# Reordering of the routed, shared and front-projection work on the scalar and tensor engines in the ROUTE and EXPERTS phases

A Trainium2 kernel in raw Bass, reviewed for correctness before it was run.

## The reference

~~~python
import numpy as np
import jax
import jax.numpy as jnp
def _softmax(x, axis=-1):
    return jax.nn.softmax(x, axis=axis)
def _gelu(x):
    return jax.nn.gelu(x, approximate=True)
def _silu(x):
    return jax.nn.silu(x)
def _sigmoid(x):
    return jax.nn.sigmoid(x)
def _layernorm(x, axis=-1, eps=1e-05):
    m = jnp.mean(x, axis=axis, keepdims=True)
    v = jnp.var(x, axis=axis, keepdims=True)
    return (x - m) / jnp.sqrt(v + eps)
def _scatter_add(tgt, idx, src, axis=0):
    return tgt.at[idx].add(src)
def _segment_sum(src, seg, n):
    return jax.ops.segment_sum(src, seg, n)
kernel_name = 'mk_prb_d1_jaxref_r4_83fe86'
def setup_inputs(seed: int=0):
    np.random.seed(seed)
    _w = jnp.asarray
    def _L0_attn_setup():
        import jax, jax.numpy as jnp
        import numpy as np
        D_MODEL = 256
        N_HEADS = 16
        HEAD_DIM = D_MODEL // N_HEADS
        EPS = 1e-05
        def _layernorm(x, g, b):
            mu = jnp.mean(x, axis=-1, keepdims=True)
            var = jnp.mean(jnp.square(x - mu), axis=-1, keepdims=True)
            return (x - mu) * jax.lax.rsqrt(var + EPS) * g + b
        def _gdn(x, Wq, Wk, Wv, Wb, Wg, Wo, bo):
            B, S, D = x.shape
            H, Dh = (N_HEADS, HEAD_DIM)
            q = (x @ Wq).reshape(B, S, H, Dh) * Dh ** (-0.5)
            k = (x @ Wk).reshape(B, S, H, Dh)
            k = k / (jnp.linalg.norm(k, axis=-1, keepdims=True) + 1e-06)
            v = (x @ Wv).reshape(B, S, H, Dh)
            beta = jax.nn.sigmoid(x @ Wb)
            g = jax.nn.sigmoid(x @ Wg)
            qt = jnp.moveaxis(q, 1, 0)
            kt = jnp.moveaxis(k, 1, 0)
            vt = jnp.moveaxis(v, 1, 0)
            bt = jnp.moveaxis(beta, 1, 0)
            gt = jnp.moveaxis(g, 1, 0)
            S0 = jnp.zeros((B, H, Dh, Dh), x.dtype)
            def step(Sst, inp):
                q_t, k_t, v_t, b_t, g_t = inp
                Sst = Sst * g_t[..., None, None]
                kS = jnp.einsum('bhk,bhkv->bhv', k_t, Sst)
                Sst = Sst + b_t[..., None, None] * jnp.einsum('bhk,bhv->bhkv', k_t, v_t - kS)
                o_t = jnp.einsum('bhk,bhkv->bhv', q_t, Sst)
                return (Sst, o_t)
            _, out = jax.lax.scan(step, S0, (qt, kt, vt, bt, gt))
            out = jnp.moveaxis(out, 0, 1).reshape(B, S, D)
            return out @ Wo + bo
        key = jax.random.key(seed)
        ks = jax.random.split(key, 16)
        B, S, D = (4, 512, D_MODEL)
        s = 0.02
        inp = {'x': jax.random.normal(ks[0], (B, S, D), dtype=jnp.float32), 'Wq': jax.random.normal(ks[1], (D, D), jnp.float32) * s, 'Wk': jax.random.normal(ks[2], (D, D), jnp.float32) * s, 'Wv': jax.random.normal(ks[3], (D, D), jnp.float32) * s, 'Wb': jax.random.normal(ks[4], (D, N_HEADS), jnp.float32) * s, 'Wg': jax.random.normal(ks[5], (D, N_HEADS), jnp.float32) * s, 'Wo': jax.random.normal(ks[6], (D, D), jnp.float32) * s, 'bo': jnp.zeros((D,), jnp.float32), 'ln1_g': jnp.ones((D,), jnp.float32), 'ln1_b': jnp.zeros((D,), jnp.float32), 'ln2_g': jnp.ones((D,), jnp.float32), 'ln2_b': jnp.zeros((D,), jnp.float32), 'w1': jax.random.normal(ks[7], (D, 4 * D), jnp.float32) * s, 'b1': jnp.zeros((4 * D,), jnp.float32), 'w2': jax.random.normal(ks[8], (4 * D, D), jnp.float32) * s, 'b2': jnp.zeros((D,), jnp.float32)}
        return inp
    _L0_attn_in = _L0_attn_setup()
    def _L0_ffn_setup():
        import jax, jax.numpy as jnp
        import numpy as np
        B, S, D = (1, 512, 256)
        E, K, F = (64, 8, 192)
        SF = 192
        C = 128
        ROUTED_SCALE = 1.0
        def _moe_forward(x, router_w, w_gate, w_up, w_down, ws_gate_up, ws_down):
            T = x.shape[0]
            logits = x.astype(jnp.float32) @ router_w.T
            probs = jax.nn.softmax(logits, axis=-1)
            topk_w, topk_ids = jax.lax.top_k(probs, K)
            topk_w = topk_w / jnp.sum(topk_w, axis=-1, keepdims=True)
            topk_w = topk_w.astype(x.dtype)
            N = T * K
            flat_e = topk_ids.reshape(-1)
            flat_w = topk_w.reshape(-1)
            tok = jnp.arange(N) // K
            onehot = flat_e[:, None] == jnp.arange(E)[None, :]
            pos = jnp.cumsum(onehot, axis=0)[jnp.arange(N), flat_e] - 1
            valid = pos < C
            idx = jnp.where(valid, flat_e * C + pos, E * C)
            x_buf = jnp.zeros((E * C + 1, x.shape[1]), x.dtype).at[idx].set(x[tok])
            xb = x_buf[:E * C].reshape(E, C, -1)
            g = jnp.einsum('ecd,edf->ecf', xb, w_gate)
            u = jnp.einsum('ecd,edf->ecf', xb, w_up)
            h = jax.nn.silu(g) * u
            y = jnp.einsum('ecf,efd->ecd', h, w_down).reshape(E * C, -1)
            safe = jnp.where(valid, idx, 0)
            contrib = y[safe] * (flat_w * valid.astype(flat_w.dtype))[:, None]
            routed = jax.ops.segment_sum(contrib, tok, num_segments=T)
            routed = routed * ROUTED_SCALE
            gu = x @ ws_gate_up
            sg, su = (gu[:, :SF], gu[:, SF:])
            shared = jax.nn.silu(sg) * su @ ws_down
            return routed + shared
        key = jax.random.key(seed)
        ks = jax.random.split(key, 7)
        w = 0.02
        return {'hidden_states': jax.random.normal(ks[0], (B, S, D), jnp.float32), 'router_w': jax.random.normal(ks[1], (E, D), jnp.float32) * w, 'w_gate': jax.random.normal(ks[2], (E, D, F), jnp.float32) * w, 'w_up': jax.random.normal(ks[3], (E, D, F), jnp.float32) * w, 'w_down': jax.random.normal(ks[4], (E, F, D), jnp.float32) * w, 'ws_gate_up': jax.random.normal(ks[5], (D, 2 * SF), jnp.float32) * w, 'ws_down': jax.random.normal(ks[6], (SF, D), jnp.float32) * w}
    _L0_ffn_in = _L0_ffn_setup()
    _d = {'L0_attn_x': _L0_attn_in['x'], 'L0_attn_Wq': _L0_attn_in['Wq'], 'L0_attn_Wk': _L0_attn_in['Wk'], 'L0_attn_Wv': _L0_attn_in['Wv'], 'L0_attn_Wb': _L0_attn_in['Wb'], 'L0_attn_Wg': _L0_attn_in['Wg'], 'L0_attn_Wo': _L0_attn_in['Wo'], 'L0_attn_bo': _L0_attn_in['bo'], 'L0_attn_ln1_g': _L0_attn_in['ln1_g'], 'L0_attn_ln1_b': _L0_attn_in['ln1_b'], 'L0_attn_ln2_g': _L0_attn_in['ln2_g'], 'L0_attn_ln2_b': _L0_attn_in['ln2_b'], 'L0_attn_w1': _L0_attn_in['w1'], 'L0_attn_b1': _L0_attn_in['b1'], 'L0_attn_w2': _L0_attn_in['w2'], 'L0_attn_b2': _L0_attn_in['b2'], 'L0_ffn_router_w': _L0_ffn_in['router_w'], 'L0_ffn_w_gate': _L0_ffn_in['w_gate'], 'L0_ffn_w_up': _L0_ffn_in['w_up'], 'L0_ffn_w_down': _L0_ffn_in['w_down'], 'L0_ffn_ws_gate_up': _L0_ffn_in['ws_gate_up'], 'L0_ffn_ws_down': _L0_ffn_in['ws_down']}
    _x0 = _d['L0_attn_x']
    _d['L0_attn_x'] = jax.random.normal(jax.random.fold_in(jax.random.key(seed), 1), (16, 512, 256), dtype=_x0.dtype)
    del _x0
    return _d
def reference(L0_attn_x, L0_attn_Wq, L0_attn_Wk, L0_attn_Wv, L0_attn_Wb, L0_attn_Wg, L0_attn_Wo, L0_attn_bo, L0_attn_ln1_g, L0_attn_ln1_b, L0_attn_ln2_g, L0_attn_ln2_b, L0_attn_w1, L0_attn_b1, L0_attn_w2, L0_attn_b2, L0_ffn_router_w, L0_ffn_w_gate, L0_ffn_w_up, L0_ffn_w_down, L0_ffn_ws_gate_up, L0_ffn_ws_down):
    def _L0_attn_ref(x, Wq, Wk, Wv, Wb, Wg, Wo, bo, ln1_g, ln1_b, ln2_g, ln2_b, w1, b1, w2, b2):
        import jax, jax.numpy as jnp
        import numpy as np
        D_MODEL = 256
        N_HEADS = 16
        HEAD_DIM = D_MODEL // N_HEADS
        EPS = 1e-05
        def _layernorm(x, g, b):
            mu = jnp.mean(x, axis=-1, keepdims=True)
            var = jnp.mean(jnp.square(x - mu), axis=-1, keepdims=True)
            return (x - mu) * jax.lax.rsqrt(var + EPS) * g + b
        def _gdn(x, Wq, Wk, Wv, Wb, Wg, Wo, bo):
            B, S, D = x.shape
            H, Dh = (N_HEADS, HEAD_DIM)
            q = (x @ Wq).reshape(B, S, H, Dh) * Dh ** (-0.5)
            k = (x @ Wk).reshape(B, S, H, Dh)
            k = k / (jnp.linalg.norm(k, axis=-1, keepdims=True) + 1e-06)
            v = (x @ Wv).reshape(B, S, H, Dh)
            beta = jax.nn.sigmoid(x @ Wb)
            g = jax.nn.sigmoid(x @ Wg)
            qt = jnp.moveaxis(q, 1, 0)
            kt = jnp.moveaxis(k, 1, 0)
            vt = jnp.moveaxis(v, 1, 0)
            bt = jnp.moveaxis(beta, 1, 0)
            gt = jnp.moveaxis(g, 1, 0)
            S0 = jnp.zeros((B, H, Dh, Dh), x.dtype)
            def step(Sst, inp):
                q_t, k_t, v_t, b_t, g_t = inp
                Sst = Sst * g_t[..., None, None]
                kS = jnp.einsum('bhk,bhkv->bhv', k_t, Sst)
                Sst = Sst + b_t[..., None, None] * jnp.einsum('bhk,bhv->bhkv', k_t, v_t - kS)
                o_t = jnp.einsum('bhk,bhkv->bhv', q_t, Sst)
                return (Sst, o_t)
            _, out = jax.lax.scan(step, S0, (qt, kt, vt, bt, gt))
            out = jnp.moveaxis(out, 0, 1).reshape(B, S, D)
            return out @ Wo + bo
        x = x + _gdn(_layernorm(x, ln1_g, ln1_b), Wq, Wk, Wv, Wb, Wg, Wo, bo)
        h = _layernorm(x, ln2_g, ln2_b)
        h = jax.nn.gelu(h @ w1 + b1, approximate=False) @ w2 + b2
        return x + h
    def _L0_ffn_ref(hidden_states, router_w, w_gate, w_up, w_down, ws_gate_up, ws_down):
        import jax, jax.numpy as jnp
        import numpy as np
        B, S, D = (1, 512, 256)
        E, K, F = (64, 8, 192)
        SF = 192
        C = 128
        ROUTED_SCALE = 1.0
        def _moe_forward(x, router_w, w_gate, w_up, w_down, ws_gate_up, ws_down):
            T = x.shape[0]
            logits = x.astype(jnp.float32) @ router_w.T
            probs = jax.nn.softmax(logits, axis=-1)
            topk_w, topk_ids = jax.lax.top_k(probs, K)
            topk_w = topk_w / jnp.sum(topk_w, axis=-1, keepdims=True)
            topk_w = topk_w.astype(x.dtype)
            N = T * K
            flat_e = topk_ids.reshape(-1)
            flat_w = topk_w.reshape(-1)
            tok = jnp.arange(N) // K
            onehot = flat_e[:, None] == jnp.arange(E)[None, :]
            pos = jnp.cumsum(onehot, axis=0)[jnp.arange(N), flat_e] - 1
            valid = pos < C
            idx = jnp.where(valid, flat_e * C + pos, E * C)
            x_buf = jnp.zeros((E * C + 1, x.shape[1]), x.dtype).at[idx].set(x[tok])
            xb = x_buf[:E * C].reshape(E, C, -1)
            g = jnp.einsum('ecd,edf->ecf', xb, w_gate)
            u = jnp.einsum('ecd,edf->ecf', xb, w_up)
            h = jax.nn.silu(g) * u
            y = jnp.einsum('ecf,efd->ecd', h, w_down).reshape(E * C, -1)
            safe = jnp.where(valid, idx, 0)
            contrib = y[safe] * (flat_w * valid.astype(flat_w.dtype))[:, None]
            routed = jax.ops.segment_sum(contrib, tok, num_segments=T)
            routed = routed * ROUTED_SCALE
            gu = x @ ws_gate_up
            sg, su = (gu[:, :SF], gu[:, SF:])
            shared = jax.nn.silu(sg) * su @ ws_down
            return routed + shared
        b, s, d = hidden_states.shape
        x = hidden_states.reshape(-1, d)
        out = _moe_forward(x, router_w, w_gate, w_up, w_down, ws_gate_up, ws_down)
        return out.reshape(b, s, d)
    x = L0_attn_x
    xn = _layernorm(x, axis=-1)
    x = x + _L0_attn_ref(xn, L0_attn_Wq, L0_attn_Wk, L0_attn_Wv, L0_attn_Wb, L0_attn_Wg, L0_attn_Wo, L0_attn_bo, L0_attn_ln1_g, L0_attn_ln1_b, L0_attn_ln2_g, L0_attn_ln2_b, L0_attn_w1, L0_attn_b1, L0_attn_w2, L0_attn_b2) + _L0_ffn_ref(xn, L0_ffn_router_w, L0_ffn_w_gate, L0_ffn_w_up, L0_ffn_w_down, L0_ffn_ws_gate_up, L0_ffn_ws_down)
    return x
_drawn_inputs = setup_inputs
def setup_inputs(seed=0):
    import zlib
    import numpy as np
    out = dict(_drawn_inputs(seed))
    spreads = {'L0_attn_bo': (0.0, 0.8),
     'L0_attn_ln1_g': (1.0, 0.6),
     'L0_attn_ln1_b': (0.0, 0.8),
     'L0_attn_ln2_g': (1.0, 0.6),
     'L0_attn_ln2_b': (0.0, 2.0),
     'L0_attn_b1': (0.0, 2.0),
     'L0_attn_b2': (0.0, 0.8)}
    factors = {'L0_attn_Wq': 8.0,
     'L0_attn_Wk': 8.0,
     'L0_attn_Wv': 8.0,
     'L0_attn_Wb': 8.0,
     'L0_attn_Wg': 8.0,
     'L0_attn_Wo': 8.0,
     'L0_ffn_router_w': 8.0,
     'L0_ffn_w_gate': 8.0,
     'L0_ffn_w_up': 8.0,
     'L0_ffn_w_down': 8.0,
     'L0_ffn_ws_gate_up': 7.717,
     'L0_ffn_ws_down': 7.734,
     'L0_attn_w1': 3.545,
     'L0_attn_w2': 2.684}
    for name, (base, spread) in spreads.items():
        noise = np.random.default_rng([zlib.crc32(name.encode()), seed]).standard_normal(out[name].shape)
        drawn = base * np.exp(spread * noise) if base else spread * noise
        out[name] = jnp.asarray(drawn.astype(out[name].dtype))
    for name, factor in factors.items():
        out[name] = (out[name] * factor).astype(out[name].dtype)
    return out
~~~

## The kernel before

This version passed the check below.

Parts that the change does not touch are left out, as marked.

~~~python
from contextlib import ExitStack
import concourse.bass as bass
from concourse import mybir
ALU = mybir.AluOpType
ACT = mybir.ActivationFunctionType
AX = mybir.AxisListType
F32 = mybir.dt.float32
BF16 = mybir.dt.bfloat16
I32 = mybir.dt.int32
P = 128
B, T, D = 16, 512, 256
H, DH = 16, 16
DC = D // P
BLK = 64
NBLK = T // BLK
ST = 8
NB2 = B // 2
NT = NBLK * NB2
E, K, CAP = 64, 8, 128
F = 192
FH = F // 2
M = 4 * D
MC = M // P
TOK = B * T
XW = D + E
EPS = 1e-5
AHEAD = 2
RT = 4
S2 = DH * DH
ROUTE, EXPERTS, BACK2, BACK2_LATE, BACK1 = range(5)
PHASES = [(ROUTE, 0, 2), (EXPERTS, 2, 2), (BACK2, 4, 2), (BACK2_LATE, 6, 1), (BACK1, 7, 1)]
FST = 2 * 16
WLD = 10 * 16
BUF = 2
def layer(nc, x, Wq, Wk, Wv, Wb, Wg, Wo, bo, ln1_g, ln1_b, ln2_g, ln2_b, w1, b1, w2, b2,
          router_wT, w_gate, w_up, w_down, ws_gate_up, ws_down, out):
    ctx = ExitStack()
    with ctx:
        def sb(name, shape, dt=F32):
            return ctx.enter_context(nc.sbuf_tensor(name, shape, dt))
        def sem(name):
            return ctx.enter_context(nc.semaphore(name))
        qkv_d = nc.dram_tensor("qkv_d", (NBLK, B, 6, P, BLK), F32, kind="Internal").ap()
        gat_d = nc.dram_tensor("gat_d", (NBLK, B, 2, H, BLK), F32, kind="Internal").ap()
        o_d = nc.dram_tensor("o_d", (NBLK, B, 2, P, BLK), F32, kind="Internal").ap()
        xw_d = nc.dram_tensor("xw_d", (TOK + P, XW), F32, kind="Internal").ap()
        acc_d = nc.dram_tensor("acc_d", (TOK + P, D), F32, kind="Internal").ap()
        cum_d = nc.dram_tensor("cum_d", (E, BLK + TOK), F32, kind="Internal").ap()
# ... lines 49 to 90 left out
        S = [sb(f"S{h}", [P, ST, 2, S2]) for h in range(BUF)]
# ... lines 92 to 95 left out
        HS = ST // 2
# ... lines 97 to 104 left out
        REG = 12288
# ... lines 106 to 131 left out
        CW = BLK + 1
# ... lines 133 to 147 left out
        EW = RT * (2 * DC * F + 2 * D)
        EX = EW + BUF * RT * (XW + D)
# ... lines 150 to 167 left out
        bank = [ctx.enter_context(nc.psum_tensor(f"bank{i}", [P, 512], F32)) for i in range(8)]
        FT, FQ, FV, TB, LG, G0, G1, YB = bank
        FRONT = (FT, FQ, FV)
# ... lines 171 to 225 left out
        UNITS_R = NT
# ... lines 227 to 255 left out
        def _(sp):
# ... lines 257 to 339 left out
            for phase, kb0, nb in PHASES:
# ... lines 341 to 378 left out
                with sp.Fori(0, nb) as kb:
# ... lines 380 to 384 left out
                    with sp.Fori(0, NB2 // 2) as jj:
                        for h in range(2):
                            I = iteration(kb0, kb, jj, h)
# ... lines 388 to 437 left out
        def _(pool):
# ... lines 439 to 526 left out
            for phase, kb0, nb in PHASES:
# ... lines 528 to 534 left out
                def body(kb, jj, h, last=False, last2=False):
                    I = iteration(kb0, kb, jj, h)
# ... lines 537 to 571 left out
        def _(dve):
# ... lines 573 to 621 left out
            GUB = [None]
# ... lines 623 to 663 left out
            OUTB = (YB, LG)
# ... lines 665 to 741 left out
            for phase, kb0, nb in PHASES:
                if phase == EXPERTS:
                    slots()
                if phase == BACK2:
                    dve.wait_ge(mlp_bias, 1)
                    v.tensor_tensor(b1_s[:, :], TB[:, 0:MC], b1_in[:, :], ALU.add).then_inc(mlp_bias, 1)
                def body(kb, jj, h, ready, last2=False):
                    I = iteration(kb0, kb, jj, h)
                    j = jj * 2 + h
                    n = kb * NB2 + j
                    dve.wait_ge(pool_staged, I + 1)
                    dve.wait_ge(act_staged, I + 1)
                    dve.wait_ge(prod_done, I * 2)
                    ready[1] = (rec_done, I * 2 + 2)
                    if phase in (BACK2, BACK2_LATE):
                        m = n + (0 if phase == BACK2 else 2 * NB2)
                        c, rs, half, use, loads = m * 2, (0, 1), h, m, m >> 1
                    elif phase == BACK1:
                        c, rs, half, use, loads = j + (6 * NB2 - h), (h,), 0, jj + 24, jj + 13
                    for s in range(ST):
                        step(I, h, s, ready)
                        if s == 1 and not last2:
                            norms(I + 2, h, 0)
                        if s == 6 and not last2:
                            norms(I + 2, h, 1)
                        if s == 3 and phase == EXPERTS:
                            stage_values(dve, v, I + 1, 1 - h)
                            stage_keys(dve, v, I + 1, 1 - h)
                        if phase in (ROUTE, EXPERTS):
                            q = n * RT + (0 if phase == ROUTE else UNITS_R)
                            r = {2: 0, 4: 1, 5: 2, 6: 3}.get(s)
                            if r is not None:
                                product(q + r, r)
                            if phase == ROUTE and s == 7:
                                top8(I)
                                top8_weights(I, h)
                        else:
                            first = 2 if phase == BACK1 else 0
                            if s == first:
                                for r in rs:
                                    back_x1(c + r, r, half)
                            if s == first + 1:
                                for r in rs:
                                    back_rstd(c + r, r)
                            if s == 6 and len(rs) == 2:
                                back_sum(c, 0, OUTB[0], half, use, loads)
                            if s == 7:
                                back_sum(c + rs[-1], rs[-1], OUTB[rs[-1]], half, use, loads)
                def pair(kb, jj, last=False):
                    ready = [None, None]
                    body(kb, jj, 0, ready, last)
                    body(kb, jj, 1, ready, last)
                    relink()
                with dve.Fori(0, nb) as kb:
                    if phase != BACK1:
                        with dve.Fori(0, NB2 // 2) as jj:
                            pair(kb, jj)
                    else:
                        with dve.Fori(0, NB2 // 2 - 1) as jj:
                            pair(kb, jj)
                        pair(kb, NB2 // 2 - 1, last=True)
            with dve.Fori(0, NB2 // 4) as jj:
                for m in range(2):
                    c = (jj * 2 + m) * 2 + 7 * NB2
                    for r in range(2):
                        back_x1(c + r, r, 1 - m)
                    for r in range(2):
                        back_rstd(c + r, r)
                    for r in range(2):
                        back_sum(c + r, r, OUTB[r], 1 - m, jj * 2 + (28 + m), jj + (12 if m == 0 else 18 - r))
                relink()
        @block.scalar
        def _(act):
            a_ = nc.scalar
            act.sem_inc(gelu_done, 1)
            act.wait_ge(raw_ld, 16 * 9)
            for c in range(DC):
                a_.activation(wqkvg[:, c, :], wraw[:, c, :], ACT.Copy, scale=lncol[:, 0, c:c + 1]).then_inc(w_scaled, 1)
            act.wait_ge(bias_mm, 1)
            a_.activation(bqkv[:, 0:2], FT[:, 0:2], ACT.Copy, scale=DH ** -0.5).then_inc(bias_done, 1)
            a_.activation(bqkv[:, 2:6], FT[:, 2:6], ACT.Copy).then_inc(bias_done, 1)
            a_.activation(bqkv[0:2 * H, 6:7], FT[0:2 * H, 6:7], ACT.Copy).then_inc(bias_done, 1)
            act.wait_ge(stats_done, 2)
            act.wait_ge(bias_done, 3)
            def front_norm(f, i, behind=0):
                act.wait_ge(xt_ld[i], (f >> 1) * 16 + 16)
                if behind is not None:
                    act.wait_ge(fT_done, f - behind)
                a_.activation(xa[i], xt[i], ACT.Identity, scale=sA[:, bass.ds(f, 1)],
                              bias=bA[:, bass.ds(f, 1)]).then_inc(xa_ready, 1)
            def front_evac(f, i, banks, behind=0):
                act.wait_ge(fT_done, f + 1)
                act.wait_ge(qkv_done, f - behind)
                a_.activation(xaT[i].rearrange("p c t -> p (c t)"), banks[0][:, 0:DC * P], ACT.Copy).then_inc(xaT_ready, 1)
            def front_out(f, i, banks):
                act.wait_ge(qkv_done, f + 1)
                act.wait_ge(f_stored[i], (f >> 1) * FST)
                for m in range(3):
                    for hg in range(2):
                        n = m * 2 + hg
                        src = banks[1][:, n * P:(n + 1) * P] if n < 4 else banks[2][:, (n - 4) * P:(n - 3) * P]
                        a_.activation(stg[i][:, :, n, :], src.rearrange("p (b t) -> p b t", b=2), ACT.Identity,
                                      bias=bqkv[:, n:n + 1], scale=DH ** -0.5 if m == 0 else 1.0)
                a_.activation(gst[i], banks[2][0:2 * H, 2 * P:3 * P], ACT.Sigmoid, bias=bqkv[0:2 * H, 6:7]).then_inc(stg_ready, 1)
            def stage_squares(L):
                par, t0 = lookup(L)
                act.wait_ge(win_ld, ((L >> 3) + 1) * WLD)
                act.wait_ge(n2_ready, L)
                for s in range(2):
                    last = a_.activation(sq[:, :, :].rearrange("p (t s) d -> p t s d", s=2)[:, :, s],
                                         win[1][:, par, s, :, bass.ds(t0, ST)].rearrange("p d t -> p t d"), ACT.Square)
                last.then_inc(sq_ready, 1)
            def stage(L, h):
                par, t0 = lookup(L)
                act.wait_ge(win_ld, ((L >> 3) + 1) * WLD)
                act.wait_ge(prod_done, L * 2)
                act.wait_ge(rec_done, L * 2)
                for s in range(2):
                    a_.activation(qs[h][:, :, s, :], win[0][:, par, s, :, bass.ds(t0, ST)].rearrange("p d t -> p t d"),
                                  ACT.Copy)
                a_.activation(g8[h][:, :, :], gwin[:, par, :, 1, bass.ds(t0, ST)].rearrange("p s t -> p t s"),
                              ACT.Copy).then_inc(act_staged, 1)
            def route_norm(I, n, h):
                act.wait_ge(x4_ld[h], (I >> 1) * 32 + 32)
                act.wait_ge(r_stored[h], (I >> 1) * 64)
                for r in range(RT):
                    tile = n + n // NB2 * ((RT - 1) * NB2) + r * NB2
                    a_.activation(xw[h][:, r, 0:D], x4[h][:, r, :], ACT.Identity, scale=rstd[:, bass.ds(tile, 1)],
                                  bias=nmr[:, bass.ds(tile, 1)]).then_inc(xn_ready, 1)
            def unit_evac(q):
                act.wait_ge(t_done, q + 1)
                act.wait_ge(gu_done, q)
                a_.activation(gT[:, :, :].rearrange("p c t -> p (c t)"), TB[:, 0:DC * P], ACT.Copy).then_inc(gT_ready, 1)
            def unit_silu(q, r):
                act.wait_ge(gu_done, q + 1)
                act.wait_ge(h_ready, q + 1)
                a_.activation(sgu[:, :], (G0, G1)[r % 2][0:FH, 0:2 * P], ACT.Silu).then_inc(sg_ready, 1)
            def route_out(q, r, h):
                act.wait_ge(y_done, q + 1)
                a_.activation(acc4[h][:, r, :], YB[:, 0:D], ACT.Copy).then_inc(acc_ready, 1)
            def expert_out(e, r, h):
                act.wait_ge(y_done, e + (UNITS_R + 1))
                a_.activation(yw[h][r], YB[:, 0:D], ACT.Copy, scale=xg[h][r][:, bass.ds(e + D, 1)]).then_inc(yw_ready, 1)
            front_norm(0, 0, None)
            front_norm(1, 1, None)
            front_evac(0, 0, FRONT0[0])
            for lo, hi in ((0, NB2 // 2 + 2), (NB2 // 2 + 2, AHEAD * NB2 // 2 - 1)):
                with act.Fori(lo, hi) as m:
                    for i in range(2):
                        f = m * 2 + i
                        front_norm(f + 2, i, 1)
                        front_evac(f + 1, 1 - i, FRONT0[1 - i], 1)
                        front_out(f, i, FRONT0[i])
                if lo == 0:
                    stage_squares(0)
                    stage(0, 0)
                    stage_squares(1)
            f = AHEAD * NB2 - 1
            front_evac(f, 1, FRONT0[1], 1)
            front_out(f - 1, 0, FRONT0[0])
            front_out(f, 1, FRONT0[1])
            act.wait_ge(stats_done, 4)
            def back_sqrt(c, r):
                act.wait_ge(ve_ready, c + 1)
                a_.activation(sd_b[:, r:r + 1], ve_b[:, r:r + 1], ACT.Sqrt).then_inc(sd_ready, 1)
            def back_norm(c, r):
                act.wait_ge(nb_ready, c + 1)
                a_.activation(hb[r], x1[r], ACT.Identity, scale=rs_b[:, r:r + 1], bias=nb_b[:, r:r + 1]).then_inc(hb_ready, 1)
            def back_evac(c, r):
                act.wait_ge(hT_done, c + 1)
                a_.activation(hT[r].rearrange("p c t -> p (c t)"), (TB, LG)[r][:, D:2 * D], ACT.Copy).then_inc(hT_ready, 1)
            def back_gelu(c, r, half):
                act.wait_ge(rows_free, 1)
                act.wait_ge(mid_done, c * 2 + (half + 1))
                for i in range(MC // 2):
                    m = half * (MC // 2) + i
                    last = a_.activation(mid[r][:, m, :], (G0, G1)[half][:, i * P:(i + 1) * P], ACT.Gelu, bias=b1_s[:, m:m + 1])
                last.then_inc(gelu_done, 1)
            for phase, kb0, nb in PHASES:
                if phase == ROUTE:
                    route_norm(0, 0, 0)
                if phase == BACK2:
                    act.wait_ge(mlp_bias, 2)
                    for c in range(DC):
                        a_.activation(w1_s[:, c, :], w1_s[:, c, :], ACT.Copy, scale=lncol[:, 2, c:c + 1]).then_inc(mlp_w, 1)
                def body(kb, jj, h, last=False, last2=False):
                    I = iteration(kb0, kb, jj, h)
                    j = jj * 2 + h
                    n = kb * NB2 + j
                    f = I + AHEAD * NB2
                    if not last2 and phase >= BACK2:
                        stage_squares(I + 2)
                    if phase in (ROUTE, EXPERTS):
                        q = n * RT + (0 if phase == ROUTE else UNITS_R)
                        unit_evac(q)
                        front_norm(f, h)
                        stage_squares(I + 2)
                        unit_silu(q, 0)
                        unit_evac(q + 1)
                        front_evac(f, h, FRONT)
                        unit_silu(q + 1, 1)
                        front_out(f, h, FRONT)
                        stage(I + 1, 1 - h)
                        unit_evac(q + 2)
                        if phase == EXPERTS:
                            expert_out(n * RT, 0, h)
                        else:
                            route_out(q, 0, h)
                        unit_silu(q + 2, 2)
                        unit_evac(q + 3)
                        if phase == EXPERTS:
                            expert_out(n * RT + 1, 1, h)
                        else:
                            route_out(q + 1, 1, h)
                        unit_silu(q + 3, 3)
                        if phase == ROUTE:
                            route_norm(I + 1, (I + 1) % (2 * NB2), 1 - h)
                        if phase == EXPERTS:
                            expert_out(n * RT + 2, 2, h)
                            expert_out(n * RT + 3, 3, h)
                        else:
                            route_out(q + 2, 2, h)
                            act.wait_ge(lg_done, I + 1)
                            act.wait_ge(w_ready, I)
                            a_.activation(lg.rearrange("p r e -> p (r e)"), LG[:, 0:RT * E], ACT.Copy).then_inc(lg_copied, 1)
                            route_out(q + 3, 3, h)
                            act.wait_ge(negm_ready, I + 1)
                            for r in range(RT):
                                x_ = a_.activation(ex[:, r, :], lg[:, r, :], ACT.Exp, bias=negm[:, r:r + 1])
                            x_.then_inc(e_ready, 1)
                            act.wait_ge(mt_done, I + 1)
                            for r in range(RT):
                                x_ = a_.activation(maskT_v[:, j, kb, r],
                                                   LG[0:E, r * P:(r + 1) * P].rearrange("e (b t) -> e b t", b=2), ACT.Copy)
                            x_.then_inc(mT_ready, 1)
                        return
                    if phase == BACK1:
                        c, rs = j + (6 * NB2 - h), (h,)
                    else:
                        c, rs = n * 2 + (0 if phase == BACK2 else 4 * NB2), (0, 1)
                    if phase == BACK2:
                        front_norm(f, h)
                        front_evac(f, h, FRONT)
                    def between():
                        if phase == BACK2:
                            front_out(f, h, FRONT)
                        if not last:
                            stage(I + 1, 1 - h)
                    back_act(c, rs, between)
                def back_act(c, rs, between):
                    for r in rs:
                        back_sqrt(c + r, r)
                    for r in rs:
                        back_norm(c + r, r)
                    for r in rs:
                        back_evac(c + r, r)
                    if between is not None:
                        between()
                    for r in rs:
                        for half in range(2):
                            back_gelu(c + r, r, half)
                with act.Fori(0, nb) as kb:
                    if phase != BACK1:
                        with act.Fori(0, NB2 // 2) as jj:
                            body(kb, jj, 0)
                            body(kb, jj, 1)
                    else:
                        with act.Fori(0, NB2 // 2 - 1) as jj:
                            body(kb, jj, 0)
                            body(kb, jj, 1)
                        body(kb, NB2 // 2 - 1, 0, last2=True)
                        body(kb, NB2 // 2 - 1, 1, last=True, last2=True)
            with act.Fori(0, NB2 // 2) as i:
                back_act(i * 2 + 7 * NB2, (0, 1), None)
        @block.tensor
        def _(pe):
            mm = nc.tensor.matmul
            pe.wait_ge(consts, 5)
            pe.wait_ge(raw_ld, 16 * 9)
            for i in range(7):
                n = P if i < 6 else 2 * H
                for c in range(DC):
                    last = mm(FT[0:n, i:i + 1], wraw[:, c, i * P:i * P + n], lncol[:, 1, c:c + 1], start=(c == 0), stop=(c == DC - 1))
            last.then_inc(bias_mm, 1)
            pe.wait_ge(w_scaled, DC)
            pe.wait_ge(bias_done, 3)
            pe.wait_ge(const_ld, 16 * 7)
            def front_T(f, h, banks=FRONT, behind=0):
                pe.wait_ge(xa_ready, f + 1)
                pe.wait_ge(xaT_ready, f - behind)
                for c in range(DC):
                    last = nc.tensor.transpose(banks[0][:, c * P:(c + 1) * P], xa[h][:, c * P:(c + 1) * P], ident[:, :])
                last.then_inc(fT_done, 1)
            def front_mm(f, h, banks=FRONT, behind=0):
                pe.wait_ge(xaT_ready, f + 1)
                pe.wait_ge(stg_ready, f - behind)
                for i in range(7):
                    n = P if i < 6 else 2 * H
                    dst = banks[1][:, i * P:(i + 1) * P] if i < 4 else banks[2][0:n, (i - 4) * P:(i - 3) * P]
                    for c in range(DC):
                        last = mm(dst, wqkvg[:, c, i * P:i * P + n], xaT[h][:, c, :], start=(c == 0), stop=(c == DC - 1))
                last.then_inc(qkv_done, 1)
            def unit_T(q, src):
                pe.wait_ge(gT_ready, q)
                for c in range(DC):
                    last = nc.tensor.transpose(TB[:, c * P:(c + 1) * P], src[:, c * P:(c + 1) * P], ident[:, :])
                last.then_inc(t_done, 1)
            def unit_gu(q, r, wg, wu):
                pe.wait_ge(h_ready, q)
                bk = (G0, G1)[r % 2]
                for i in range(4):
                    w = wg if i < 2 else wu
                    for c in range(DC):
                        last = mm(bk[0:FH, i * P:(i + 1) * P], w[:, c, (i % 2) * FH:(i % 2 + 1) * FH], gT[:, c, :],
                                  start=(c == 0), stop=(c == DC - 1))
                last.then_inc(gu_done, 1)
            def unit_y(q, wd, bias, tokens):
                pe.wait_ge(h_ready, q + 2)
                for c in range(2):
                    last = mm(YB[:, 0:D], hg_s[:, c, :], wd[:, c, :], start=(c == 0), stop=(c == 1 and bias is None))
                if bias is not None:
                    mm(YB[:, 0:D], ones[0:1, :], bias, start=False, stop=False)
                    last = mm(YB[:, 0:D], ident[:, :], tokens, start=False, stop=True)
                last.then_inc(y_done, 1)
            front_T(0, 0, FRONT0[0])
            front_T(1, 1, FRONT0[1], 1)
            front_mm(0, 0, FRONT0[0])
            with pe.Fori(0, AHEAD * NB2 // 2 - 1) as m:
                for i in range(2):
                    f = m * 2 + i + 2
                    front_T(f, i, FRONT0[i], 1)
                    front_mm(f - 1, 1 - i, FRONT0[1 - i], 1)
            front_mm(AHEAD * NB2 - 1, 1, FRONT0[1], 1)
            def route_T(h, q, r):
                pe.wait_ge(xn_ready, q + 1)
                unit_T(q, xw[h][:, r, :])
            def route_gu(I, q, r):
                pe.wait_ge(gT_ready, q + 1)
                if r == 0:
                    pe.wait_ge(mT_ready, I)
                for c in range(DC):
                    last = mm(LG[:, r * E:(r + 1) * E], gT[:, c, :], rw_s[:, c, :], start=(c == 0), stop=(c == DC - 1))
                if r == RT - 1:
                    last.then_inc(lg_done, 1)
                unit_gu(q, r, wsgu_s[:, :, 0:F], wsgu_s[:, :, F:2 * F])
            def route_y(q, r, h):
                pe.wait_ge(acc_ready, q)
                unit_y(q, wsd_s[:, :, :], b2_s[0:1, :], x4[h][:, r, :])
            def expert_T(n, q, r, h):
                pe.wait_ge(g_ld[h][r], (n >> 1) * 16 + 16)
                unit_T(q, xg[h][r])
            def expert_gu(n, q, r):
                pe.wait_ge(gT_ready, q + 1)
                pe.wait_ge(ew_ld[r], n * 48 + 48)
                unit_gu(q, r, ew_g[r], ew_u[r])
            def expert_y(e, r):
                pe.wait_ge(yw_ready, e)
                unit_y(e + UNITS_R, ew_d[r], None, None)
            def back_attn(c, r, half, use):
                pe.wait_ge(bk_ld[half][r], use * 48 + 48)
                if r == 1:
                    pe.wait_ge(fin_ready, c - 1)
                bk = (TB, LG)[r]
                for g in range(2):
                    mm(bk[:, 0:D], oT[half][r][:, g].rearrange("p b t -> p (b t)"), wo_s[:, g, :], start=(g == 0), stop=False)
                mm(bk[:, 0:D], ones[0:1, :], bo_s[0:1, :], start=False, stop=True).then_inc(at_done, 1)
            def back_T(c, r):
                pe.wait_ge(hb_ready, c + 1)
                for i in range(DC):
                    last = nc.tensor.transpose((TB, LG)[r][:, D + i * P:D + (i + 1) * P], hb[r][:, i * P:(i + 1) * P], ident[:, :])
                last.then_inc(hT_done, 1)
            def back_mid(c, r, half):
                if half == 0:
                    pe.wait_ge(hT_ready, c + 1)
                pe.wait_ge(gelu_done, c * 2 + half)
                for i in range(MC // 2):
                    m = half * (MC // 2) + i
                    for k in range(DC):
                        last = mm((G0, G1)[half][:, i * P:(i + 1) * P], w1_s[:, k, m * P:(m + 1) * P], hT[r][:, k, :],
                                  start=(k == 0), stop=(k == DC - 1))
                last.then_inc(mid_done, 1)
            def back_out(c, r):
                pe.wait_ge(gelu_done, c * 2 + 3)
                pe.wait_ge(mlp_ld, 32)
                if r == 0:
                    pe.wait_ge(fin_ready, c)
                for m in range(MC):
                    mm((YB, LG)[r][:, 0:D], mid[r][:, m, :], w2_s[:, m, :], start=(m == 0), stop=False)
                mm((YB, LG)[r][:, 0:D], ident[:, :], x1[r], start=False, stop=True).then_inc(out_done, 1)
            def back_mlp(c, rs):
                for r in rs:
                    back_T(c + r, r)
                back_mid(c + rs[0], rs[0], 0)
                back_mid(c + rs[0], rs[0], 1)
                if len(rs) == 2:
                    back_mid(c + 1, 1, 0)
                    back_out(c, 0)
                    back_mid(c + 1, 1, 1)
                back_out(c + rs[-1], rs[-1])
            for phase, kb0, nb in PHASES:
                if phase == EXPERTS:
                    pe.wait_ge(mT_ready, 2 * NB2)
                    with pe.Fori(0, E // RT // 2) as i:
                        for a in range(2):
                            pe.wait_ge(onh_ready, i * 2 + (a + 1))
                            pe.wait_ge(slot_used, i * 2 + a)
                            for r in range(RT):
                                last = mm((LG, TB)[a][:, r * CW:(r + 1) * CW], onh[a][:, r, :], diff[a][:, r, :], start=True, stop=True)
                            last.then_inc(slot_mm, 1)
                    pe.wait_ge(slot_used, E // RT + 1)
                    pe.wait_ge(acc_ready, NT)
                if phase == BACK2:
                    pe.wait_ge(h_ready, NT + E + 1)
                    pe.wait_ge(yw_ready, E)
                    pe.wait_ge(mlp_ld, 16)
                    for m in range(MC):
                        for c in range(DC):
                            last = mm(TB[:, m:m + 1], w1_s[:, c, m * P:(m + 1) * P], lncol[:, 3, c:c + 1],
                                      start=(c == 0), stop=(c == DC - 1))
                    last.then_inc(mlp_bias, 1)
                    pe.wait_ge(mlp_bias, 2)
                    pe.wait_ge(mlp_w, DC)
                with pe.Fori(0, nb) as kb:
                    with pe.Fori(0, NB2 // 2) as jj:
                        for h in range(2):
                            I = iteration(kb0, kb, jj, h)
                            j = jj * 2 + h
                            n = kb * NB2 + j
                            f = I + AHEAD * NB2
                            if phase == ROUTE:
                                q = n * RT
                                route_T(h, q, 0)
                                route_gu(I, q, 0)
                                route_T(h, q + 1, 1)
                                front_T(f, h)
                                route_gu(I, q + 1, 1)
                                front_mm(f, h)
                                route_y(q, 0, h)
                                route_T(h, q + 2, 2)
                                route_gu(I, q + 2, 2)
                                route_y(q + 1, 1, h)
                                route_T(h, q + 3, 3)
                                route_gu(I, q + 3, 3)
                                route_y(q + 2, 2, h)
                                route_y(q + 3, 3, h)
                                pe.wait_ge(mask_ready, I + 1)
                                pe.wait_ge(lg_copied, I + 1)
                                pe.sem_inc(passed, 1)
                                for r in range(RT):
                                    last = nc.tensor.transpose(LG[0:E, r * P:(r + 1) * P], mk[:, r, :], ident[:, :])
                                last.then_inc(mt_done, 1)
                            elif phase == EXPERTS:
                                q = n * RT + UNITS_R
                                expert_T(n, q, 0, h)
                                expert_gu(n, q, 0)
                                expert_T(n, q + 1, 1, h)
                                front_T(f, h)
                                expert_gu(n, q + 1, 1)
                                front_mm(f, h)
                                expert_y(n * RT, 0)
                                expert_T(n, q + 2, 2, h)
                                expert_gu(n, q + 2, 2)
                                expert_y(n * RT + 1, 1)
                                expert_T(n, q + 3, 3, h)
                                expert_gu(n, q + 3, 3)
                                expert_y(n * RT + 2, 2)
                                expert_y(n * RT + 3, 3)
                            else:
                                if phase == BACK1:
                                    c, rs, half, use = j + (6 * NB2 - h), (h,), 0, jj + 13
                                else:
                                    m = n + (0 if phase == BACK2 else 2 * NB2)
                                    c, rs, half, use = m * 2, (0, 1), h, m >> 1
                                for r in rs:
                                    back_attn(c + r, r, half, use)
                                if phase == BACK2:
                                    front_T(f, h)
                                    front_mm(f, h)
                                back_mlp(c, rs)
            with pe.Fori(0, NB2 // 4) as jj:
                for m in range(2):
                    c = (jj * 2 + m) * 2 + 7 * NB2
                    for r in range(2):
                        back_attn(c + r, r, 1 - m, jj + (12 if m == 0 else 18 - r))
                    back_mlp(c, (0, 1))
_INS = ['L0_attn_x', 'L0_attn_Wq', 'L0_attn_Wk', 'L0_attn_Wv', 'L0_attn_Wb', 'L0_attn_Wg', 'L0_attn_Wo', 'L0_attn_bo',
        'L0_attn_ln1_g', 'L0_attn_ln1_b', 'L0_attn_ln2_g', 'L0_attn_ln2_b', 'L0_attn_w1', 'L0_attn_b1', 'L0_attn_w2',
        'L0_attn_b2', 'L0_ffn_router_w', 'L0_ffn_w_gate', 'L0_ffn_w_up', 'L0_ffn_w_down', 'L0_ffn_ws_gate_up',
        'L0_ffn_ws_down']
def kernel(**inputs):
    import numpy as _np
    import concourse.bacc as _bacc
    from concourse import mybir as _mybir
    from concourse.bass_utils import run_bass_kernel_spmd as _run
    nc = _bacc.Bacc("TRN2", target_bir_lowering=False, num_devices=1)
    arrays, args = {}, []
    for name in _INS:
        a = _np.asarray(inputs[name])
        if name == 'L0_ffn_router_w':
            a = a.T
        a = _np.ascontiguousarray(a)
        arrays[f"in_{name}"] = a
        args.append(nc.dram_tensor(f"in_{name}", a.shape, _mybir.dt.from_np(a.dtype), kind="ExternalInput").ap())
    out = nc.dram_tensor("out_0", (B, T, D), _mybir.dt.float32, kind="ExternalOutput").ap()
    layer(nc, *args, out)
    r = _run(nc, [arrays], core_ids=[0])
    return r.results[0]["out_0"]
~~~

## The change

The change deepens the software pipeline of the four MoE units handled in each iteration. On the tensor engine the third unit's transpose moves ahead of `front_mm`, and its gate/up matmuls move ahead of the first unit's down projection. On the scalar engine the PSUM evacuations and SiLUs of the third and fourth units move earlier, while `stage` and the output copies move later. The aim is to keep the tensor engine supplied with ready transposed activations, with no new buffers or semaphores.

~~~diff
--- before.py
+++ after.py
@@ -939,22 +939,22 @@
                         unit_silu(q, 0)
                         unit_evac(q + 1)
                         front_evac(f, h, FRONT)
                         unit_silu(q + 1, 1)
+                        unit_evac(q + 2)
                         front_out(f, h, FRONT)
-                        stage(I + 1, 1 - h)
-                        unit_evac(q + 2)
+                        unit_silu(q + 2, 2)
+                        unit_evac(q + 3)
                         if phase == EXPERTS:
                             expert_out(n * RT, 0, h)
                         else:
                             route_out(q, 0, h)
-                        unit_silu(q + 2, 2)
-                        unit_evac(q + 3)
+                        unit_silu(q + 3, 3)
+                        stage(I + 1, 1 - h)
                         if phase == EXPERTS:
                             expert_out(n * RT + 1, 1, h)
                         else:
                             route_out(q + 1, 1, h)
-                        unit_silu(q + 3, 3)
                         if phase == ROUTE:
                             route_norm(I + 1, (I + 1) % (2 * NB2), 1 - h)
                         if phase == EXPERTS:
                             expert_out(n * RT + 2, 2, h)
@@ -1174,12 +1174,12 @@
                                 route_gu(I, q, 0)
                                 route_T(h, q + 1, 1)
                                 front_T(f, h)
                                 route_gu(I, q + 1, 1)
+                                route_T(h, q + 2, 2)
                                 front_mm(f, h)
+                                route_gu(I, q + 2, 2)
                                 route_y(q, 0, h)
-                                route_T(h, q + 2, 2)
-                                route_gu(I, q + 2, 2)
                                 route_y(q + 1, 1, h)
                                 route_T(h, q + 3, 3)
                                 route_gu(I, q + 3, 3)
                                 route_y(q + 2, 2, h)
@@ -1196,12 +1196,12 @@
                                 expert_gu(n, q, 0)
                                 expert_T(n, q + 1, 1, h)
                                 front_T(f, h)
                                 expert_gu(n, q + 1, 1)
+                                expert_T(n, q + 2, 2, h)
                                 front_mm(f, h)
+                                expert_gu(n, q + 2, 2)
                                 expert_y(n * RT, 0)
-                                expert_T(n, q + 2, 2, h)
-                                expert_gu(n, q + 2, 2)
                                 expert_y(n * RT + 1, 1)
                                 expert_T(n, q + 3, 3, h)
                                 expert_gu(n, q + 3, 3)
                                 expert_y(n * RT + 2, 2)
~~~

## The check

The check is the build for the chip, then a run in the instruction-level simulator with its race detector on. The run must end, and the outputs must be finite and agree with the reference within bounds. The ways it can end:

A. it passes
B. a data race: two accesses to the same memory (SBUF, PSUM or DRAM) that nothing orders, a PSUM bank conflict among them
C. a semaphore race: a wait that different increments can meet, or an increment or clear that is not ordered with a wait and can change what the wait sees
D. deadlock or hang: instructions wait on each other for ever, whether the build finds the cycle, the simulator stops, or the run times out
E. NaN or inf turns up in an output or on the way
F. wrong values: finite, but they differ from the reference by more than the check allows
G. a read of memory that was never written or still holds another tile's data, or an access out of bounds
H. the build refuses the kernel: no space, an operand or instruction that the hardware rules do not allow, or a check of the builder such as low-precision accumulation
I. the chip stops the program with an error

## The review, before the run

Only program order on ACT and PE changes. The banks, buffers and increment counts stay as they were. The question is therefore whether every wait is still met by something issued earlier, and whether each single-buffered resource keeps its guard.

**TB and `gT`.** `unit_T(q+2)` writes TB after `pe.wait_ge(gT_ready, q)`, which for this unit means `unit_evac(q+1)` has read TB. `unit_evac(q+2)` overwrites `gT` after `act.wait_ge(gu_done, q)`, which means `gu(q+1)` has finished reading it. Both remain safe, and PE issues T(q+2) and gu(q+1) without needing anything later on ACT.

**Front path.** `front_mm(f)` needs `xaT_ready` f+1 from `front_evac`, which is still ahead of the moved code. It also needs `stg_ready` f from the previous iteration. `front_out` waits for `qkv_done` f+1. PE now issues T(q+2) before `front_mm`, and T(q+2) waits on nothing later than `unit_evac(q+1)`. This part is safe.

**G0/G1, `sgu`, `hg_s`.** `gu(q+2)` waits for `h_ready` q+2, so the first unit's product has left G0. `unit_silu(q+2)` waits for `h_ready` q+3, so `sgu` is free. That product may need `y(q)`, which PE issues right after `gu(q+2)` without depending on later ACT work. This part is safe.

**`stage(I+1)`.** Its waits on `prod_done` and `rec_done` concern I·2 + 2, which is earlier recurrence work. Moving it later delays the next iteration and adds no dependency of its own.

**YB.** This is one bank, written by every `unit_y` and read by `route_out` or `expert_out`. In ROUTE its reuse is guarded by `pe.wait_ge(acc_ready, q)` in `route_y`, and in EXPERTS by `pe.wait_ge(yw_ready, e)`. So the second unit's `y` cannot issue until ACT has copied the first unit's result. The waits `pe.wait_ge(acc_ready, NT)` for 64 units and `act.wait_ge(y_done, q + 1)` fit counters that start at zero. A head start on `acc_ready` would have left YB unguarded in the version that passed.

Take the first ROUTE trip, q = 0.

PE issues, in order:
- T0, gu0, T1, `front_T`, gu1, T2, `front_mm`, gu2, y0
- `route_y(q + 1, 1, h)`, which needs `acc_ready` ≥ 1
- `route_T(h, q + 3, 3)`

ACT issues, in order:
- evac0, silu0, evac1, silu1, evac2, `front_out`, silu2
- `unit_evac(q + 3)`, which needs `t_done` ≥ 4
- `route_out(q, 0, h)`, which makes `acc_ready` 1

When PE reaches y1, three unit transposes have completed and `t_done` is 3. `acc_ready` is 0. PE cannot pass y1 until `route_out(0)` runs. ACT cannot reach `route_out(0)` until T3 has run, and T3 sits behind y1 on PE. `t_done` is raised by `unit_T` and `acc_ready` by `route_out`, so neither count can move. Both streams are in order. The skill page on the TensorEngine allows only weight loads to be pulled ahead, so T3 cannot overtake y1.

The earlier ACT waits are all reachable. silu2 needs gu2 and the product of unit 1, and that product needs at most y0, which has been issued. ACT therefore really arrives at `unit_evac(3)`. The old order broke this cycle because `route_out(q)` stood before `unit_silu(q + 2, 2)` and `unit_evac(q + 3)`.

EXPERTS has the same cycle: `expert_y(n * RT + 1, 1)` needs `yw_ready` n·RT+1, while `expert_out(n * RT, 0, h)` stands after `unit_evac(q + 3)`. ROUTE runs first and stops in its first iteration.

**Numerics, shapes, initialisation.** No operand, scale or layout changed, so nothing new is read unwritten.

The least trustworthy place is `unit_evac(q + 3)` ahead of the first output copy on ACT, against `route_y(q + 1, 1, h)` ahead of `route_T(h, q + 3, 3)` on PE.

A 2%, B 1%, C 1%, D 95%, E 0%, F 0%, G 0%, H 1%, I 0%.

Forecast: D.

## The result

The version deadlocked.

~~~text
DeadlockException: Deadlock detected!
simulate(): machine quiescent with 17 timeline(s) still parked — deadlock:
  core 0 I-2010: parked on SemWait { wait: SyncWait { sync_type: semaphore, id: 132, ant_name: Some("rec_done"), wait_mode: sem_ge_reg, wait_value: None, wait_reg: Some("Pool_tmp_2007") }, receive_overhead_ns: 8 }
  core 0 I-3729: parked on SemWait { wait: SyncWait { sync_type: semaphore, id: 143, ant_name: Some("y_done"), wait_mode: sem_ge_reg, wait_value: None, wait_reg: Some("DVE_tmp_3700") }, receive_overhead_ns: 7 }
  core 0 I-3731: parked on DeviceAcquire { device: Engine { engine: DVE, component: WAIT_STAGE }, role: OTHER, parts: DeviceParts { mask: 65535, mode: 0 } }
  core 0 I-3733: parked on DeviceAcquire { device: Engine { engine: DVE, component: WAIT_STAGE }, role: OTHER, parts: DeviceParts { mask: 65535, mode: 0 } }
  core 0 I-3735: parked on DeviceAcquire { device: Engine { engine: DVE, component: WAIT_STAGE }, role: OTHER, parts: DeviceParts { mask: 65535, mode: 0 } }
  core 0 I-3737: parked on DeviceAcquire { device: Engine { engine: DVE, component: WAIT_STAGE }, role: OTHER, parts: DeviceParts { mask: 65535, mode: 0 } }
  core 0 I-3739: parked on DeviceAcquire { device: Engine { engine: DVE, component: WAIT_STAGE }, role: OTHER, parts: DeviceParts { mask: 65535, mode: 0 } }
  core 0 I-3741: parked on DeviceAcquire { device: Engine { engine: DVE, component: WAIT_STAGE }, role: OTHER, parts: DeviceParts { mask: 65535, mode: 0 } }
  core 0 I-3743: parked on DeviceAcquire { device: Engine { engine: DVE, component: WAIT_STAGE }, role: OTHER, parts: DeviceParts { mask: 65535, mode: 0 } }
  core 0 I-3745: parked on DeviceAcquire { device: Engine { engine: DVE, component: WAIT_STAGE }, role: OTHER, parts: DeviceParts { mask: 65535, mode: 0 } }
  core 0 I-3753: parked on DeviceAcquire { device: Engine { engine: DVE, component: ISSUE_QUEUE }, role: OTHER, parts: DeviceParts { mask: 65535, mode: 0 } }
  core 0 I-464: parked on SemWait { wait: SyncWait { sync_type: semaphore, id: 150, ant_name: Some("w_ready"), wait_mode: sem_ge_reg, wait_value: None, wait_reg: Some("SP_tmp_418") }, receive_overhead_ns: 0 }
  core 0 I-7110: parked on SemWait { wait: SyncWait { sync_type: semaphore, id: 138, ant_name: Some("t_done"), wait_mode: sem_ge_reg, wait_value: None, wait_reg: Some("Activation_tmp_7107") }, receive_overhead_ns: 4 }
  core 0 I-8980: parked on SemWait { wait: SyncWait { sync_type: semaphore, id: 144, ant_name: Some("acc_ready"), wait_mode: sem_ge_reg, wait_value: N
~~~

## The repair

A later version passed the same check. Against the failing version:

~~~diff
--- before.py
+++ after.py
@@ -1173,21 +1173,21 @@
                                 route_T(h, q, 0)
                                 route_gu(I, q, 0)
                                 route_T(h, q + 1, 1)
                                 front_T(f, h)
                                 route_gu(I, q + 1, 1)
                                 route_T(h, q + 2, 2)
                                 front_mm(f, h)
                                 route_gu(I, q + 2, 2)
                                 route_y(q, 0, h)
-                                route_y(q + 1, 1, h)
                                 route_T(h, q + 3, 3)
                                 route_gu(I, q + 3, 3)
+                                route_y(q + 1, 1, h)
                                 route_y(q + 2, 2, h)
                                 route_y(q + 3, 3, h)
                                 pe.wait_ge(mask_ready, I + 1)
                                 pe.wait_ge(lg_copied, I + 1)
                                 pe.sem_inc(passed, 1)
                                 for r in range(RT):
                                     last = nc.tensor.transpose(LG[0:E, r * P:(r + 1) * P], mk[:, r, :], ident[:, :])
                                 last.then_inc(mt_done, 1)
                             elif phase == EXPERTS:
@@ -1195,21 +1195,21 @@
                                 expert_T(n, q, 0, h)
                                 expert_gu(n, q, 0)
                                 expert_T(n, q + 1, 1, h)
                                 front_T(f, h)
                                 expert_gu(n, q + 1, 1)
                                 expert_T(n, q + 2, 2, h)
                                 front_mm(f, h)
                                 expert_gu(n, q + 2, 2)
                                 expert_y(n * RT, 0)
-                                expert_y(n * RT + 1, 1)
                                 expert_T(n, q + 3, 3, h)
                                 expert_gu(n, q + 3, 3)
+                                expert_y(n * RT + 1, 1)
                                 expert_y(n * RT + 2, 2)
                                 expert_y(n * RT + 3, 3)
                             else:
                                 if phase == BACK1:
                                     c, rs, half, use = j + (6 * NB2 - h), (h,), 0, jj + 13
                                 else:
                                     m = n + (0 if phase == BACK2 else 2 * NB2)
                                     c, rs, half, use = m * 2, (0, 1), h, m >> 1
                                 for r in rs:
~~~

## Which parts matter

Each of these was run through the same check:

- only the part of the repair at lines 1182 to 1185 (from `route_y(q + 1, 1, h)`) of the failing version: deadlocked, as before
- only the part of the repair at lines 1204 to 1207 (from `expert_y(n * RT + 1, 1)`) of the failing version: deadlocked, as before

## Why

The fault is a cycle of waits between two in-order streams, the scalar engine and the tensor engine. It appears in both changed phases.

**Code order in ROUTE, failing version.**
- Tensor engine: `route_gu(I, q + 2, 2)`, `route_y(q, 0, h)`, `route_y(q + 1, 1, h)`, `route_T(h, q + 3, 3)`.
- Scalar engine: `unit_silu(q + 2, 2)`, `unit_evac(q + 3)`, `route_out(q, 0, h)`.

**Counts in the first ROUTE trip, q = 0.**
- The tensor engine has run three unit transposes, so `t_done` is 3. The first output copy has not run, so `acc_ready` is 0.
- `route_y(q + 1, 1, h)` executes `pe.wait_ge(acc_ready, q)` with the value 1. In the printed code only `route_out(q, 0, h)` can supply it.
- `unit_evac(q + 3)` executes `act.wait_ge(t_done, q + 1)` with the value 4. In the printed code only `route_T(h, q + 3, 3)` can supply it.
- `route_out` stands behind that evacuation, and `route_T` stands behind that `route_y`. Neither engine can move.

The report agrees. I-7110 is parked on `t_done` with the register `Activation_tmp_7107`, and I-8980 is parked on `acc_ready`.

The vector engine's wait on `y_done` fits the product of unit 2 waiting for the output matmul of unit 1, but the body of `product` is left out. The parks on `rec_done` and `w_ready` look like consequences, though the printed code does not trace them.

`route_y(q + 1, 1, h)` already stood ahead of `route_T(h, q + 3, 3)` in the version that passed. There the scalar engine ran `route_out(q, 0, h)` before `unit_silu(q + 2, 2)` and `unit_evac(q + 3)`. Moving that copy behind the evacuation closed the cycle. By the printed orders, moving the third unit's transpose and gate/up matmuls on the tensor engine is not part of it, though no run separates the two.

**EXPERTS has the same shape.** With UNITS_R = 64 and n = 0, `unit_evac(q + 3)` needs `t_done` of 68 while it stands at 67. `expert_y(n * RT + 1, 1)` needs `yw_ready` of 1 while it is 0, because `expert_out(n * RT, 0, h)` follows the evacuation.

**The repair** puts the second unit's output matmul behind the fourth unit's transpose and gate/up in both phases. Now T3 in the first ROUTE trip needs `gT_ready` 3, from the third evacuation, and `xn_ready` 4, from the `route_norm` ahead of the loop, so `t_done` reaches 4. The fourth evacuation completes, and gu3 can run. It needs `h_ready` 3, the product of unit 1, which does not depend on y1. The first copy then raises `acc_ready`, and y1 proceeds. The dependency is removed, and the guard on YB stays, so this is a cure.

Both parts are needed. The EXPERTS part alone leaves the ROUTE cycle, and the ROUTE part alone also deadlocked. Since the full repair passes, the unrepaired EXPERTS order accounts for that second deadlock, although its report is not printed.

Restoring the old place of the first copy on the scalar engine should also break the cycle; this was not run. The report gives no register values, so the first trip comes from counting, not from the tool.

## On a chip

The chip would hang too. Each side waits on a semaphore that only a later instruction of the other stream raises, and the Trainium skill page "Debugging Trainium Hangs" names an unsatisfiable set of semaphore waits as a cause of a kernel hang. The page "TensorE: Matmul & The Clock Gate" allows only weight loads to be pulled ahead, so the blocked transpose could not overtake; no chip run is shown.

## The review in hindsight

The review was right, in the letter and in the cause. The deciding step was to write both instruction orders side by side for q = 0 and put numbers on the two semaphores: "When PE reaches y1, three unit transposes have completed and `t_done` is 3. `acc_ready` is 0." It also showed that the earlier scalar waits are reachable, so the engine really arrives at `unit_evac(q + 3)`; the parked `t_done` wait agrees with that.

Its statement that EXPERTS has the same cycle is borne out by the run with only the ROUTE lines repaired, which still deadlocked.

One step was thinner than it read. Of `stage(I+1)` the review said its waits concern "earlier recurrence work". The increments of `prod_done` and `rec_done` are in lines left out, so the printed code could not establish that. The repaired version keeps `stage` in its new place and passes, so no harm followed.

## What to carry to other kernels

When work is moved within one engine's stream for deeper pipelining, write the producer and consumer streams side by side for one trip and put a number on every wait. A single-buffered resource such as YB makes its copy-out a prerequisite of the next unit's output, so that copy must not stand behind a wait on work that the engine writing that output issues after it. Check every phase that repeats the pattern: here either phase left unrepaired still deadlocked.
